# A change to a kernel

A Trainium2 kernel in Tile. Each change is traced through the code before it is run; then its result is given, and at the end why.

## The inputs

From the reference program:

~~~python
kernel_name = 'mk_conv_attn_hybrid_d4_conv_nhwc128_a96a21'
~~~

The reference program's inputs, by name, type and shape:

~~~text
x: float32 [4, 56, 56, 128]
L0_conv_ln1_w: float32 [128]
L0_conv_ln1_b: float32 [128]
L0_conv_w_qkv: float32 [128, 384]
L0_conv_b_qkv: float32 [384]
L0_conv_rpb: float32 [4, 49]
L0_conv_w_proj: float32 [128, 128]
L0_conv_b_proj: float32 [128]
L0_conv_ln2_w: float32 [128]
L0_conv_ln2_b: float32 [128]
L0_conv_w_fc1: float32 [128, 512]
L0_conv_b_fc1: float32 [512]
L0_conv_w_fc2: float32 [512, 128]
L0_conv_b_fc2: float32 [128]
L1_conv_Wf: float32 [128, 128]
L1_conv_bf: float32 [128]
L1_conv_Wi: float32 [128, 128]
L1_conv_bi: float32 [128]
L1_conv_Wd: float32 [128, 128]
L1_conv_bd: float32 [128]
L1_conv_A_real: float32 [64, 7, 7]
L1_conv_A_imag: float32 [64, 7, 7]
L1_conv_B_real: float32 [64, 7, 7]
L1_conv_B_imag: float32 [64, 7, 7]
L2_attn_Wq: float32 [128, 128]
L2_attn_bq: float32 [128]
L2_attn_Wk: float32 [128, 128]
L2_attn_bk: float32 [128]
L2_attn_Wv: float32 [128, 128]
L2_attn_bv: float32 [128]
L2_ffn_router_w: float32 [128, 8]
L2_ffn_router_b: float32 [8]
L2_ffn_expert_w: float32 [8, 128, 128]
L2_ffn_expert_b: float32 [8, 128]
L3_attn_rotation_params: float32 [16384]
L3_attn_entangle_params: float32 [16384]
L3_attn_Wq: float32 [128, 128]
L3_attn_Wk: float32 [128, 128]
L3_attn_Wv: float32 [128, 128]
L3_ffn_gate_w: float32 [64, 128]
L3_ffn_gate_b: float32 [64]
L3_ffn_weight1: float32 [64, 129, 512]
L3_ffn_weight2: float32 [64, 513, 128]
~~~

## The kernel

This version passes the check below. Parts that the changes do not touch are left out, as marked.

~~~python
from contextlib import ExitStack
import numpy as np
import concourse.bass as bass
import concourse.tile as tile
from concourse import mybir
from concourse.masks import make_identity
F32 = mybir.dt.float32
BF16 = mybir.dt.bfloat16
F16 = mybir.dt.float16
I32 = mybir.dt.int32
AF = mybir.ActivationFunctionType
ALU = mybir.AluOpType
# ... lines 13 to 15 left out
B, H, W, C = 4, 56, 56, 128
TOK = H * W
P = 2 * W
NT = TOK // P
GT = 4
NG = NT // GT
GW = GT * P
NH, HD = 4, 32
K7 = 7
WP = W + K7 - 1
KW = 8 * WP
# ... lines 27 to 31 left out
HALF = TOK // 2
NE = 8
EC, HID, KT = 64, 512, 8
HC = HID // 128
# ... lines 36 to 43 stand in the diff
    ("add_attention", -1),
    ("sums", 0),
    ("more_sums", 0),
    ("norm_ahead", 3),
# ... lines 48 to 106 left out
KK = 128
NK = -(-TOK // KK)
LK = TOK - (NK - 1) * KK
UT = 2
AHEAD = 4
# ... lines 112 to 115 left out
SPANS = [range(g, min(g + 2, NG)) for g in range(0, NG, 2)]
# ... lines 117 to 124 left out
class Env:
    def __init__(self, ctx, tc, ins, out):
        self.tc, self.nc, self.ins, self.out = tc, tc.nc, ins, out
        nc = self.nc
        pool = ctx.enter_context(tc.tile_pool(name="shared", bufs=1))
        self.x = [pool.tile([P, NT, C], F32, tag=f"x{b}", name=f"x{b}") for b in range(B)]
        self.ident = pool.tile([128, 128], F32, tag="ident", name="ident")
        make_identity(nc, self.ident)
        self.ones = pool.tile([128, 128], F32, tag="ones", name="ones")
        nc.gpsimd.memset(self.ones, 1.0)
        self.magic = pool.tile([128, NT], mybir.dt.int32, tag="magic", name="magic")
        nc.vector.memset(self.magic, 0x5F3759DF)
        self.exponent = pool.tile([128, NT], F32, tag="exponent", name="exponent")
        nc.gpsimd.memset(self.exponent, -0.5)
        self.eps = pool.tile([128, 1], F32, tag="eps", name="eps")
        nc.gpsimd.memset(self.eps, 1e-5)
        self.again = pool.tile([1, 1], mybir.dt.int32, tag="again", name="again")
        nc.vector.memset(self.again, 1)
        self.flip = 0
    def fetch(self, b, groups=None):
# ... lines 145 to 156 left out
    def load(self, pool, name, src):
# ... lines 158 to 186 left out
def neighbourhood_of_any_scores(env: Env):
    for b in range(B):
        env.fetch(b)
    with ExitStack() as ctx:
        tc, nc, ins = env.tc, env.nc, env.ins
        cp = ctx.enter_context(tc.tile_pool(name="a_const", bufs=1))
        dp = ctx.enter_context(tc.tile_pool(name="a_dram", bufs=1, space=DRAM))
        bp = ctx.enter_context(tc.tile_pool(name="a_big", bufs=1))
        sp = ctx.enter_context(tc.tile_pool(name="a_small", bufs=2))
# ... lines 196 to 213 left out
        spread = dp.tile([P, NH, KW], F32, tag="spread", name="spread")
# ... lines 215 to 428 left out
def neighbourhood_of_safe_scores(env: Env, f, work):
    with ExitStack() as ctx:
        tc, nc, ins = env.tc, env.nc, env.ins
        cp = ctx.enter_context(tc.tile_pool(name="n_const", bufs=1))
        bp = ctx.enter_context(tc.tile_pool(name="n_big", bufs=1))
        sp = ctx.enter_context(tc.tile_pool(name="n_small", bufs=3))
# ... lines 435 to 469 left out
        held = [{} for _ in range(n)]
# ... lines 471 to 561 left out
        def weights(i, half):
# ... lines 563 to 795 left out
def inverse_root(env, pool, var, into=None):
# ... lines 797 to 822 left out
class Flow:
    def __init__(self, env, ctx, inner=None):
        tc = self.tc = env.tc
        self.ps_scores = ctx.enter_context(tc.tile_pool(name="f_ps_s", bufs=2, space=PSUM))
        self.ps_sums = ctx.enter_context(tc.tile_pool(name="f_ps_o", bufs=2, space=PSUM))
        self.banks = ctx.enter_context(ExitStack())
        self.more_scores = self.banks.enter_context(tc.tile_pool(name="f_ps_s3", bufs=1, space=PSUM))
        self.psum = self.banks.enter_context(tc.tile_pool(name="f_ps", bufs=3, space=PSUM))
        self.score = 0
        self.small = (inner or ctx).enter_context(tc.tile_pool(name="f_small", bufs=2))
        self.const = (inner or ctx).enter_context(tc.tile_pool(name="f_const", bufs=1))
        self.work = (inner or ctx).enter_context(tc.tile_pool(name="f_work", bufs=2))
# ... lines 835 to 838 left out
    def to_pieces(self):
        self.banks.close()
        self.more_scores = None
        self.psum = self.banks.enter_context(
            self.tc.tile_pool(name="f_ps4", bufs=4, space=PSUM)
# ... lines 844 to 863 left out
class Recurrence:
    SIDES = [slice(i * C2, (i + 1) * C2) for i in range(2)]
    def __init__(self, env, ctx, late):
        self.env, self.is_late = env, late
        nc = env.nc
        cp = ctx.enter_context(env.tc.tile_pool(name="s_const", bufs=1, side="right"))
        self.gates_w = cp.tile([128, 3, C], F32, tag="gates_w", name="gates_w")
        self.gates_b = cp.tile([128, 4, 2], F32, tag="gates_b", name="gates_b")
        self.late = cp.tile([128, 1], F32, tag="late", name="late")
        self.group = cp.tile([128, C], F32, tag="group", name="group")
        self.half = cp.tile([128, 1], F32, tag="half", name="half")
        nc.gpsimd.memset(self.half, 0.5)
        self.tiny = cp.tile([128, 1], F32, tag="tiny", name="tiny")
        nc.gpsimd.memset(self.tiny, 1e-8)
        self.fa = cp.tile([128, 3, HALF], F32, tag="fa", name="fa")
        self.fb = cp.tile([128, 2, HALF], F32, tag="fb", name="fb")
        self.fa2 = self.fa[:, 2, :]
        self.taps = cp.tile([WAVES, 2, 2, C2], F32, tag="taps", name="taps")
        self.xT = cp.tile([128, TOK], F32, tag="xT", name="xT")
        self.parts = cp.tile([128, 21, UT * P], F32, tag="parts", name="parts")
        self.small = ctx.enter_context(env.tc.tile_pool(name="s_small", bufs=2, side="right"))
    def transforms(self, psum):
        nc, ins, n = self.env.nc, self.env.ins, HALF // 8
# ... lines 887 to 896 left out
        def load(c0):
# ... lines 898 to 901 left out
        early = range(0, 2 * n, n)
# ... lines 903 to 918 left out
        def products(c0):
            cols = slice(c0, c0 + n)
            waves, mag, _ = places(c0)
            if c0 not in early:
                load(c0)
            for i, out in enumerate((self.fa[:, 0:2], self.fb)):
                f_ps = psum.tile([128, 2, n], F32, tag="one", name="f_ps")
                for j in range(2):
                    for k, side in enumerate(self.SIDES):
                        nc.tensor.matmul(
                            f_ps[side, j, :], self.taps[:, i, j, :], waves[:, k, :],
                            start=True, stop=True,
                        )
                nc.scalar.copy(out[:, :, cols], f_ps)
            nc.scalar.activation(self.fa2[:, cols], self.fa[:, 0, cols], AF.Square)
            nc.scalar.activation(mag, self.fa[:, 1, cols], AF.Square)
# ... lines 935 to 957 left out
    def steps(self, b, psum):
        env, nc, sides = self.env, self.env.nc, self.SIDES
        sp, x, xT = self.small, env.x[b], self.xT
        held = {}
# ... lines 962 to 996 left out
        def unit(t0):
# ... lines 998 to 1008 left out
            def products(a, c):
                nc.vector.tensor_tensor(v["p1"], twice(a[:, 0]), c, ALU.mult)
                nc.vector.tensor_tensor(v["p2"], twice(a[:, 1]), c, ALU.mult)
# ... lines 1012 to 1015 left out
            def gate(i, out, func, scale=1.0):
# ... lines 1017 to 1125 left out
            back = {}
            def turned_back():
                back["y"] = y_ps = psum.tile([P, UT, 2, C], F32, tag="one", name="y_ps")
# ... lines 1129 to 1143 left out
            return {
# ... lines 1145 to 1161 left out
                "steps": lambda: products(fa, v["h"]),
# ... lines 1163 to 1178 left out
    def pieces(self, b, psum):
        tokens, mean, squares, root, normalise, units = self.steps(b, psum)
        out = tokens + [mean] + squares + [root] + normalise
        last = []
        for unit in units:
            unit["gates"] = lambda gates=[unit.pop(name) for name in self.GATES]: run_all(gates)
            out += [unit[name] for name in self.BEGIN] + last
            out += [step for name, step in unit.items() if name not in self.BEGIN + self.END]
            last = [unit[name] for name in self.END]
        return out + last
    def plan(self, psum, start, statistics, root_of_all):
        plan = {}
        def put(i, at, step):
            plan.setdefault((i, at), []).append(step)
        def put_all(table, i, steps):
            for period, at, name in table:
                put(i + period, at, steps[name])
        constants, parts = self.transforms(psum)
        put(1, 0, constants)
        for i, steps in enumerate(parts, 1):
            put_all(WAVES_AT, i, dict(zip(("products", "squared", "magnitudes", "scaled"), steps)))
# ... lines 1200 to 1204 left out
        for u, unit in enumerate(units):
            unit["statistics"] = lambda u=u: statistics(tiles_of(u))
            if unit is units[-1]:
                unit["statistics"] = lambda u=u: (statistics(tiles_of(u)), root_of_all())
            put_all(WORK, start + 2 + 2 * u, unit)
        return plan
# ... lines 1211 to 1218 stand in the diff
        self.experts = env.load(cp, "experts", ins["L2_ffn_expert_w"].rearrange("e d c -> d e c"))
        self.router = env.load(cp, "router", ins["L2_ffn_router_w"])
        expert_b = work.tile([128, GW], F32, tag="xnT_m", name="expert_b")[:NE, :C]
        nc.sync.dma_start(expert_b, ins["L2_ffn_expert_b"])
# ... lines 1223 to 1226 left out
        for i in range(2):
# ... lines 1228 to 1230 left out
            for e in range(4):
                nc.tensor.matmul(
                    bias[:, e * C : (e + 1) * C],
                    env.ident[:NE, 4 * i + e : 4 * i + e + 1].to_broadcast([NE, 128]), expert_b,
# ... lines 1235 to 1238 left out
        nc.tensor.matmul(sums[:, :NE], env.ones, self.router, start=True, stop=True)
        shift(self.router, sums[:, :NE], router_b)
        self.early = cp.tile([P, NE], F32, tag="early", name="early")
        for i in range(NE):
            nc.gpsimd.memset(self.early[:, i : i + 1], float(NE - i))
    def pieces(self, b, spans, places="m"):
        return [sum(self.parts(b, span, places), []) for span in spans]
    def front(self, b, span, held, rows):
        take, turns, (logits, top, _), _ = self.parts(b, span, "m", held, rows)
        return take + turns + [logits, top, self.second]
    def parts(self, b, span, places, image=None, rows=None):
        shared = places == "t" and span[0] == NG - 1
        env, nc, flow, sp = self.env, self.env.nc, self.flow, self.small
        x, n = env.x[b], len(span) * GT
        full = [P, n, NE]
        held = {"xnT": {}}
        take, norm = span_norms(env, sp, b, span, places, 1.0)
        def small(shape, name, bufs=None):
            most = (2 if places == "m" else 1) * GT
            t = sp.tile(
                [P, most] + shape[2:], F32, tag=f"{name}_{places}", name=name, bufs=bufs or 2
            )
            return t[:, :n]
        def over_experts(a):
            return a.unsqueeze(2).to_broadcast(full)
# ... lines 1264 to 1287 left out
        def logits():
            l_ps = flow.one([128, 512], "l_ps")
            for i in range(n):
                nc.tensor.matmul(
                    l_ps[:P, i * NE : (i + 1) * NE],
                    held["xnT"][span[i // GT]][:, i % GT * P : (i % GT + 1) * P],
# ... lines 1294 to 1296 left out
            logit = l_ps[:P, : n * NE].rearrange("p (t e) -> p t e", e=NE)
# ... lines 1298 to 1306 left out
        def gates():
            p, first = held["p"], held["top"]
            second = likeliest(held["rest"])
            held["gate"] = gate = small(full, "gate")
            nc.vector.tensor_tensor(gate, first, second, ALU.add)
            nc.vector.tensor_tensor(gate, gate, p, ALU.mult)
            total = small([P, n], "total", 1)
            nc.vector.tensor_reduce(total, gate, AX.X, ALU.add)
            nc.vector.reciprocal(total, total)
            nc.vector.tensor_tensor(gate, gate, over_experts(total), ALU.mult)
        def second():
            of = slice(span[0] * GT, span[0] * GT + n)
            chosen, gate = image["chosen"][:, :, of, :], image["gate"][:, :, of]
            nc.vector.tensor_copy(chosen[:, 0], held["top"])
            nc.vector.tensor_copy(chosen[:, 1], likeliest(held["rest"]))
            most = 2 * GT
            p = sp.tile([P, 2, most, NE], F32, tag="of_two", name="of_two", bufs=1)[:, :, :n]
            nc.vector.tensor_tensor(
                p, chosen, held["p"].unsqueeze(1).to_broadcast([P, 2, n, NE]), ALU.mult
            )
            nc.vector.tensor_reduce(gate, p, AX.X, ALU.add)
            total = small([P, n], "total", 1)
            nc.vector.tensor_tensor(total, gate[:, 0], gate[:, 1], ALU.add)
            nc.vector.reciprocal(total, total)
            nc.vector.tensor_tensor(
                gate, gate, total.unsqueeze(1).to_broadcast([P, 2, n]), ALU.mult
            )
# ... lines 1334 to 1340 stand in the diff
                    pool, tag = (flow.ps_scores, "s") if j == 1 else (flow.ps_sums, "o")
                    y_ps = pool.tile([P, 4, C], F32, tag=tag, name="y_ps")
                else:
                    y_ps = flow.one([P, 4, C], "y_ps")
# ... lines 1345 to 1348 left out
                if by_scalar:
                    for e in range(4):
                        at = 4 * i + e
                        nc.scalar.activation(
                            gated[:, at, :], y_ps[:, e, :], AF.Identity,
                            scale=gate[:, at : at + 1],
# ... lines 1355 to 1357 left out
                nc.vector.tensor_tensor(
                    gated[:, some, :], y_ps, gate[:, some].unsqueeze(2).to_broadcast([P, 4, C]),
# ... lines 1360 to 1362 left out
            for n in (4, 2, 1):
                by.tensor_tensor(
                    gated[:, :n, :], gated[:, :n, :], gated[:, n : 2 * n, :], ALU.add
                )
            by.tensor_tensor(x[:, g * GT + j, :], x[:, g * GT + j, :], gated[:, 0, :], ALU.add)
        return [
            [costing(1.8 * len(span), take)],
            sum([
                [costing(0.6, lambda g=g: tokens(g)), costing(0.6, lambda g=g: turned(g), True)]
                for g in span
            ], []),
            [costing(1.3, logits, True), costing(1.3, top), costing(1.8, gates)],
            sum([
                [costing(2.8, lambda g=g, j=j: all_experts(g, j), True) for j in range(GT)]
                for g in span
            ], []),
        ]
class SortedMixture:
    def __init__(self, env, ctx, flow, mixture, scratch):
        self.env, self.flow, self.mixture = env, flow, mixture
        nc = env.nc
# ... lines 1384 to 1390 stand in the diff
        self.experts = dp.tile([NE, 128, C], F32, tag="o_w", name="o_w")
        nc.sync.dma_start(self.experts.rearrange("e d c -> d e c"), mixture.experts)
        self.rings, self.turn, at = {}, {}, 0
        for name, n in (("got", 3), ("xs", 3), ("xsT", 2), ("w", 2), ("y", 2)):
# ... lines 1395 to 1403 left out
        self.places = counted([P, 128], "o_places", [[1, 128]], dtype=F16)
        self.ids = counted([P, NT], "o_ids", [[P, NT]], base=-HALF, by=1)
        self.starts = counted([P, NT - 3], "o_starts", [[128, NT - 3]])
        self.tiles = counted([1, SLOTS], "o_tiles", [[1, SLOTS]])
        own = counted([P, 1], "o_own", [[1, 1]], by=1)
        self.lower = counted([P, NE, NE], "o_lower", [[1, NE], [-1, NE]])
        nc.vector.tensor_scalar(self.lower, self.lower, 0.0, None, ALU.is_gt)
        self.before = cp.tile([P, P], BF16, tag="o_before", name="o_before")
# ... lines 1412 to 1414 left out
    def ring(self, name):
        turn = self.turn[name]
        self.turn[name] = (turn + 1) % len(self.rings[name])
        return self.rings[name][turn]
    def pieces(self, b):
        env, nc, flow, sp = self.env, self.env.nc, self.flow, self.small
        x = env.x[b]
        rows, given, out = self.rows[b], self.given[b], self.out[b]
        held = {}
        def small(shape, name, dtype=F32, bufs=1):
            return sp.tile(shape, dtype, tag=name, name=name, bufs=bufs)
        def begin():
            held["chosen"] = small([P, 2, NT, NE], "o_chosen", BF16)
            held["gate"] = small([P, 2, NT], "o_gate", bufs=2)
            held["slot"] = small([P, 2 * NT], "o_slot", I32, 2)
        front = [costing(0.1, begin)]
        for span in SPANS:
            front += self.mixture.front(b, span, held, rows)
        def ranks():
            both = small([P, NT * NE], "o_both", BF16)
            chosen = held["chosen"]
            nc.vector.tensor_tensor(
                both.rearrange("p (t e) -> p t e", e=NE), chosen[:, 0], chosen[:, 1], ALU.add
            )
            r_ps = flow.one([128, 512], "r_ps")
            n = NT * NE
# ... lines 1441 to 1447 stand in the diff
            nc.vector.memset(c[:, :pad], 0.0)
            nc.scalar.copy(a[:, pad:], r_ps[:P, n : 2 * n].rearrange("p (t e) -> p t e", e=NE))
            for by in (1, 2, 4, 8, 16):
                nc.vector.tensor_tensor(
# ... lines 1452 to 1458 stand in the diff
            )
            full = [P, NE, len(range(0, TOK, 128))]
            counts = two[0][:, : NE * full[2]].rearrange("p (e m) -> p e m", e=NE)
            nc.vector.tensor_tensor(
                counts, a[:, pad + NT - 1].unsqueeze(2).to_broadcast(full),
                self.starts.unsqueeze(1).to_broadcast(full), ALU.is_gt,
            )
            tiles = small([P, NE], "o_n")
            nc.vector.tensor_reduce(tiles, counts, AX.X, ALU.add)
            low = work[:, 4 * n : 4 * n + NE * NE].rearrange("p (e f) -> p e f", e=NE)
            nc.vector.tensor_tensor(
                low, self.lower, tiles.unsqueeze(1).to_broadcast([P, NE, NE]), ALU.mult
            )
            base = small([P, NE], "o_base")
            nc.vector.tensor_reduce(base, low, AX.X, ALU.add)
            nc.vector.scalar_tensor_tensor(
                rank, base.unsqueeze(1).to_broadcast([P, NT, NE]), 128.0, rank, ALU.mult, ALU.add
            )
            of = two[0].rearrange("p (k t e) -> p k t e", k=2, e=NE)
            nc.vector.tensor_tensor(
                of, chosen, rank.unsqueeze(1).to_broadcast([P, 2, NT, NE]), ALU.mult
            )
            slot = small([P, 2 * NT], "o_at")
            nc.vector.tensor_reduce(
                slot.rearrange("p (k t) -> p k t", k=2), of, AX.X, ALU.add
# ... lines 1484 to 1490 stand in the diff
            nc.vector.tensor_scalar(part, held["slot"], 7, None, ALU.logical_shift_right)
            nc.vector.tensor_copy(high, part)
            nc.vector.tensor_tensor(base[:1], base[:1], tiles[:1], ALU.add)
            full = [1, SLOTS, NE - 1]
            past = two[1][:1, : SLOTS * (NE - 1)].rearrange("p (s e) -> p s e", e=NE - 1)
            nc.vector.tensor_tensor(
                past, base[:1, : NE - 1].unsqueeze(1).to_broadcast(full),
                self.tiles.unsqueeze(2).to_broadcast(full), ALU.is_le,
            )
            expert = small([1, SLOTS], "o_expert")
            nc.vector.tensor_reduce(expert, past, AX.X, ALU.add)
            held["expert"] = small([1, SLOTS], "o_experts", I32)
            nc.vector.tensor_copy(held["expert"], expert)
        def whose(some):
# ... lines 1505 to 1515 stand in the diff
                )
                nc.tensor.matmul(
                    held["id_ps"][:, :64], low, high, start=i == 0, stop=i == 2 * NT - 1
                )
            if some[-1] == 2 * NT - 1:
                held["id"] = small([128, SLOTS], "o_id", I32)
                nc.vector.tensor_scalar(
                    held["id"], held["id_ps"][:, :SLOTS], float(HALF), None, ALU.add
                )
        def fetch(c):
# ... lines 1526 to 1538 stand in the diff
            for a in range(4):
                held["row"] = nc.sync.dma_start(
                    xs[32 * a : 32 * (a + 1), :].rearrange("p (f i) -> p f i", i=32),
                    squares[a][:, 8 * c : 8 * (c + 1), :],
                )
        def weights(c):
            last = held["row"]
            w = held["w", c] = self.ring("w").rearrange("p (j c) -> p j c", j=2)
            for j in range(2):
                at = 2 * c + j
                with env.tc.issue_after(last.ins):
                    e = nc.sync.value_load(
                        held["expert"][:, at : at + 1], min_val=0, max_val=NE - 1
# ... lines 1552 to 1555 left out
        def apply(c):
            xsT = self.ring("xsT")
            nc.vector.transpose(xsT, held.pop(("xs", c)))
            w = held.pop(("w", c))
            y_ps = flow.one([128, 2, C], "y_ps")
            for j in range(2):
                nc.tensor.matmul(
# ... lines 1563 to 1600 stand in the diff
        for i in range(n):
            piece = costing(0.0, lambda step=step, i=i: step(i), apart)
            piece.list = name + "_tiles" * apart
            at.append((start + (i + lag) * pace, rank, piece))
    at.sort(key=lambda one: one[:2])
    return [(when, piece) for when, _, piece in at]
def spread(start, end, pieces):
    due, total = costs(pieces)
    return [(start + (end - start) * at / total, piece) for at, piece in zip(due, pieces)]
def timed(total, *lists):
    return Timed(total, sorted(sum(lists, []), key=lambda one: one[0]))
# ... lines 1612 to 1614 left out
def listed(name, pieces):
    for piece in pieces:
        piece.list = name
    return pieces
# ... lines 1619 to 1625 left out
class Paced:
    def __init__(self, pieces):
        self.pieces, self.at = pieces, 0
        self.due, self.total = costs(pieces)
# ... lines 1630 to 1641 left out
class Timed(Paced):
    def __init__(self, total, pieces):
        self.pieces, self.at = [piece for _, piece in pieces], 0
        self.due, self.total = [when for when, _ in pieces], total
def span_norms(env, small, b, span, places, shift=0.0):
    nc, n, out = env.nc, len(span) * GT, {}
    def take():
        st = small.tile([P, n, 6], F32, tag=f"g_st{n}", name="g_st", bufs=1)
        for i in range(n):
# ... lines 1651 to 1657 stand in the diff
            nc.gpsimd.tensor_tensor(rs, var, env.exponent[:P, :n], ALU.pow)
        out["off"] = off = small.tile([P, n], F32, tag=f"g_off{n}_{places}", name="g_off")
        nc.vector.scalar_tensor_tensor(off, mean2, -0.5, rs, ALU.mult, ALU.mult)
        if shift:
            nc.vector.tensor_scalar(off, off, shift, None, ALU.add)
    return take, out
def normal(env, work, tag, b, g, norm, span, shared=False):
    xn = work.tile([P, GT, C], F32, tag=f"xn_{tag}", name="xn", bufs=1)
    for j in range(GT):
        i = span.index(g) * GT + j
# ... lines 1668 to 1678 left out
class FarAttention:
    def __init__(self, env, ctx, flow, work):
        self.env, self.flow, self.work = env, flow, work
        nc, ins = env.nc, env.ins
        self.cp = cp = ctx.enter_context(env.tc.tile_pool(name="d_const", bufs=1, side="right"))
        self.small = ctx.enter_context(env.tc.tile_pool(name="d_small", bufs=2, side="right"))
        self.inner = ctx.enter_context(ExitStack())
        self.held = [
            stack.enter_context(env.tc.tile_pool(name=name, bufs=1, side="right"))
            for stack, name in ((ctx, "d_outer"), (self.inner, "d_inner"))
        ]
        norm = work.tile([128, GW], F32, tag="xnT_m", name="norm")[:, : 2 * 129]
        norm = norm.rearrange("p (i c) -> p i c", i=2)
        nc.sync.dma_start(norm, ins["norm_channels"])
        self.norm = cp.tile([128, 2, 128], BF16, tag="norm16", name="norm16")
        nc.vector.tensor_copy(self.norm, norm[:, :, :128])
        self.one = cp.tile([128, 2, 1], F32, tag="one16", name="one16")
        nc.vector.tensor_copy(self.one, norm[:, :, 128:129])
        self.q_w = cp.tile([128, NR, 32], F32, tag="q_w", name="q_w")
        self.k_w = cp.tile([128, 32], F32, tag="k_w", name="k_w")
        nc.gpsimd.memset(self.q_w, 0.0)
        nc.gpsimd.memset(self.k_w, 0.0)
        self.far = cp.tile([128, 1], F32, tag="far", name="far")
        self.half = cp.tile([128, 1], F32, tag="half", name="half")
        n = B * NG * (NR * NC + 1)
        self.found = cp.tile([128, n], F32, tag="found", name="found")
        nc.gpsimd.memset(self.found, 0.0)
        self.most, self.sums = 0, n
    def weights(self):
        env, nc, flow, cp, ins = self.env, self.env.nc, self.flow, self.cp, self.env.ins
# ... lines 1709 to 1743 left out
    def image(self, b, spans, places="d"):
        env, nc, flow, sp = self.env, self.env.nc, self.flow, self.small
        x = env.x[b]
        held = {"q": {}}
# ... lines 1748 to 1763 left out
        def products(g):
            square = self.work.tile([128, C * GT], F32, tag=f"xn_{places}", name="square", bufs=1)
            square = square.bitcast(BF16)
            k_square = sp.tile([128, LW], BF16, tag=f"square_{places}", name="k_square", bufs=1)
            n, step = (P, P) if g < NG - 1 else (LW, LP)
            q_ps, k_ps = flow.one([128, 512], "q_ps"), flow.one([128, 512], "k_ps")
            nc.tensor.matmul(
                q_ps[:, :GW], self.q_w.rearrange("p r d -> p (r d)"), held["xnT"],
                start=True, stop=True,
            )
            for r in range(NR):
                nc.tensor.matmul(
                    k_ps[32 * r : 32 * (r + 1), :n], self.k_w,
                    held["xnT"][:, r * step : r * step + n], start=True, stop=True,
                )
            held["q"][g] = q = pool.tile([128, GW], BF16, tag=f"q_near{g}", name="q_near")
            held["raw"] = raw = (
                (q, square[:, :GW], q_ps),
                (held["k"][:, g * P : g * P + n], k_square[:, :n], k_ps),
            )
            for out, squares, ps in raw:
                found = ps[:, : out.shape[1]]
                nc.scalar.activation(squares, found, AF.Square)
                nc.scalar.copy(out, found)
# ... lines 1788 to 1794 left out
        def bounds(g, c, parts, by="both"):
# ... lines 1796 to 1860 left out
    def decide(self):
        env, nc, sp = self.env, self.env.nc, self.small
# ... lines 1863 to 1866 left out
        far = sp.tile([128, 2], F32, tag="is_far", name="is_far")
# ... lines 1868 to 1877 left out
class Attention:
    def __init__(self, env, ctx, flow, soft):
        self.env, self.flow, self.soft = env, flow, soft
        self.minus_k2 = {}
        nc, ins = env.nc, env.ins
        big = ctx.enter_context(env.tc.tile_pool(name="t_big", bufs=1))
        self.keep = big.tile([KK, NK, C], F32, tag="keep", name="keep")
        self.xnT = big.tile([128, NK * KK], F32, tag="xnT", name="xnT")
        cp, ps = flow.const, flow.psum
        self.w_out = {}
        if soft is not None:
            self.w_out["s"] = soft["w_out"]
        self.minus = cp.tile([128, 128], F32, tag="minus1", name="minus1")
        nc.gpsimd.memset(self.minus, -1.0 / C)
    def kernel_weights(self):
        env, cp, ps, held = self.env, self.flow.const, self.flow.psum, {}
        ins = env.ins
# ... lines 1895 to 1910 left out
        env, nc, flow = self.env, self.env.nc, self.flow
# ... lines 1912 to 1943 left out
        nc, flow = self.env.nc, self.flow
# ... lines 1945 to 1962 left out
    def weights(self, kind, b, k, z):
        nc, flow = self.env.nc, self.flow
# ... lines 1965 to 1983 left out
        env, nc, flow = self.env, self.env.nc, self.flow
# ... lines 1985 to 1998 left out
    def run(self, mains, first, background, trail):
        nc, flow = self.env.nc, self.flow
# ... lines 2001 to 2015 left out
        early = AHEAD + 6
# ... lines 2017 to 2073 left out
def product(env, pool, psum, name, a, c, scale=1.0):
# ... lines 2075 to 2080 left out
def value_weights(env, pool, psum, w, bias=None):
# ... lines 2082 to 2093 left out
class ExpertChoice:
    def __init__(self, env, ctx, flow):
        self.env, self.flow = env, flow
        nc, ins = env.nc, env.ins
        cp = ctx.enter_context(env.tc.tile_pool(name="e_const", bufs=1, side="right"))
        self.work = ctx.enter_context(env.tc.tile_pool(name="e_work", bufs=2, side="right"))
# ... lines 2100 to 2114 left out
        self.small = ctx.enter_context(env.tc.tile_pool(name="e_small", bufs=2, side="right"))
        dp = ctx.enter_context(env.tc.tile_pool(name="e_dram", bufs=1, space=DRAM))
# ... lines 2117 to 2122 left out
    def weights(self, pool, units):
# ... lines 2124 to 2126 left out
    def pieces(self, b, places="d"):
        steps = self.steps(b, places, [range(NG)])
        first = [costing(1.8, lambda g=g: steps["statistics"](g)) for g in range(NG)]
        first.append(costing(3.0, lambda: steps["root"](range(NG))))
        first.append(costing(0.1, lambda: steps["store"](range(NG))))
        for g in range(NG):
            for cost, name, apart in (
                (0.5, "tokens", False), (0.5, "turned", True), (1.4, "logits", True)
            ):
                first.append(costing(cost, lambda name=name, g=g: steps[name](g), apart))
        return first + [
            costing(5.0, steps["choose"]), costing(5.0, steps["marked"]),
            *[costing(0.7, lambda g=g: steps["weighed"](g)) for g in range(NG)],
            costing(0.1, steps["gather"]), costing(1.0, steps["pooled"], True),
        ]
    def steps(self, b, places, norms_of):
        env, nc, flow = self.env, self.env.nc, self.flow
        sp, x = self.small, env.x[b]
# ... lines 2145 to 2147 left out
        held, last = {}, len(places) > 1
        span = range(NG)
# ... lines 2150 to 2183 left out
        def store(groups):
            of = slice(groups[0] * GT, (groups[-1] + 1) * GT)
            rows_of = self.rows[b].rearrange("(t p) c -> p t c", p=P)
            nc.sync.dma_start(rows_of[:, of, :C], x[:, of, :])
            nc.sync.dma_start(rows_of[:, of, C : C + 1], rs[:, of].unsqueeze(2))
        KH = KT // 2
        halves = [(slice(i * EC, (i + 1) * EC), slice(i * KH, (i + 1) * KH)) for i in range(2)]
        by = nc.vector if last else nc.gpsimd
        def choose():
# ... lines 2193 to 2196 left out
            held["got"] = got = sp.tile([2 * EC, KH, C + 1], F32, tag="c_got", name="c_got", bufs=1)
# ... lines 2198 to 2225 left out
        def gather():
            got, share = held["got"], held["share"]
# ... lines 2228 to 2250 left out
    def experts(self, ctx, pool, units, others=()):
        env, nc, flow = self.env, self.env.nc, self.flow
        self.at = units
        self.late = ctx.enter_context(env.tc.tile_pool(name="e_late", bufs=2))
# ... lines 2255 to 2338 left out
        env, nc, flow = self.env, self.env.nc, self.flow
# ... lines 2340 to 2415 left out
def normalised_transposed(env, xnT, b, small, work, psum, keep=None):
# ... lines 2417 to 2430 left out
def softmax_of_any_scores(env: Env):
    with ExitStack() as ctx:
        tc, nc, ins = env.tc, env.nc, env.ins
        cp = ctx.enter_context(tc.tile_pool(name="g_const", bufs=1))
        bp = ctx.enter_context(tc.tile_pool(name="g_big", bufs=1))
        sp = ctx.enter_context(tc.tile_pool(name="g_small", bufs=2))
# ... lines 2437 to 2553 left out
def folded_weights(env: Env, ctx):
    tc, nc, ins = env.tc, env.nc, env.ins
# ... lines 2556 to 2567 left out
    with (
        tc.tile_pool(name="w_setup", bufs=1) as up,
        tc.tile_pool(name="w_ps", bufs=2, space=PSUM) as ps,
# ... lines 2571 to 2673 left out
def layers_of_safe_scores(env: Env, f, soft):
    with ExitStack() as ctx:
        tc = env.tc
        right, mixing = ExitStack(), ExitStack()
        recurrence = Recurrence(env, right, True)
        first = {}
        def work(psum, free):
# ... lines 2681 to 2683 left out
        neighbourhood_of_safe_scores(env, f, work)
        inner = ctx.enter_context(ExitStack())
        flow = Flow(env, ctx, inner)
# ... lines 2687 to 2690 left out
        held = {}
        def background(i):
            lists, out, after = [], None, lambda: None
            if i == 0:
# ... lines 2695 to 2697 left out
                lists = [pieces, second[:half]]
            elif i == 1:
                half = len(held["second"]) // 2
                pieces, out = both(held["second"][half:], 2)
                lists = [pieces, recurrence.pieces(3, flow.psum)]
# ... lines 2703 to 2736 stand in the diff
            groups, mean, add, bounds = held["far"].image(b, [range(NG)])
            return (
                listed("far", sum(groups, [])), listed("far", [mean] + add),
                listed("bounds", bounds),
            )
        def chosen(b):
            return listed("far", held["choice"].pieces(b))
        def to_mixture():
            right.close()
# ... lines 2746 to 2752 stand in the diff
            run_all(far.weights())
        def trail(i):
            if i < B - 1:
                return None
            spans = [range(g, g + 1) for g in range(NG)]
            mixture, held["last"] = held["mixture"].pieces(i, spans, "t"), held["far"].image(i, spans, "t")
            held["tails"] = [m + g for m, g in zip(mixture, held["last"][0])]
            return held["tails"]
        attention.run([("s", b) for b in range(B)], first["out"], background, trail)
        inner.close()
        choice, far = held["choice"], held["far"]
        _, mean, add, bounds = held["last"]
        halves = [
            (lambda by="both", g=g, c=c, parts=parts: bounds[g * (NC + 1) + c](parts, by))
# ... lines 2767 to 2770 left out
        def beside(by, n):
            for _ in range(n):
                halves.pop(0)(by)
# ... lines 2774 to 2778 left out
        ):
            *tail, products, with_norms = held["tails"][-1]
# ... lines 2781 to 2784 left out
            mixing.close()
            far.inner.close()
            more = ctx.enter_context(tc.tile_pool(name="e_more", bufs=UNITS))
            choice.weights(more, range(UNITS))
            mean()
            early, late = range(3), range(3, NG)
            of = choice.steps(B - 1, "dm", [early, late])
# ... lines 2792 to 2795 left out
            for g in early:
# ... lines 2797 to 2799 left out
            of["root"](early)
# ... lines 2801 to 2831 left out
    for which, pieces in enumerate(lists):
# ... lines 2833 to 2835 left out
def layers_of_any_scores(env: Env):
    neighbourhood_of_any_scores(env)
    with ExitStack() as ctx:
        recurrence = Recurrence(env, ctx, False)
        psum = ctx.enter_context(env.tc.tile_pool(name="s_ps", bufs=4, space=PSUM))
# ... lines 2841 to 2845 left out
    with ExitStack() as ctx:
        with ExitStack() as inner:
# ... lines 2848 to 2850 left out
            work = inner.enter_context(env.tc.tile_pool(name="m_work", bufs=2, side="right"))
            mixture = Mixture(env, inner, flow, work)
# ... lines 2853 to 2863 left out
        choice = ExpertChoice(env, ctx, flow)
# ... lines 2865 to 2872 left out
        env = Env(ctx, tc, ins, out)
# ... lines 2874 to 2884 left out
    ins = {
        k: nc.dram_tensor(f"in_{k}", a.shape, mybir.dt.from_np(a.dtype), kind="ExternalInput").ap()
        for k, a in arrays.items()
    }
# ... lines 2889 to 2893 left out
~~~

## The check

Each version is built for the chip and then run in the instruction-level simulator with its race detector on. The run must end, and the outputs must be finite and agree with the reference within bounds. A version can fail by a data race, a semaphore race, a deadlock, NaN or inf, wrong values, a read of memory that it has not written, or a refusal by the build. The simulator fills memory that was never written with NaN and refuses most reads of bytes that still belong to an earlier tile. Tile gives a tile its slot at its first write; tiles of one tag take their slots in the order in which the code first writes them, while other ready work may be reordered; a deadlock over slots is found when the kernel is built.

## Change 1, to the kernel above

~~~diff
--- before.py
+++ after.py
@@ -36,8 +36,6 @@
 ET = 4
 NQ = EC // ET
 SLOTS = 2 * TOK // 128 + NE - 1
-PLAN = 290, (0, 55), (60, 3.0), (62, 145), (178, 3.4), (155, 4.2)
-LAST = 400, (0, 3.2), (8, 80), (86, 3.4), (212, 2.9), (10, 72), (112, 95), (305, 56)
 PERIOD = (
     ("exp_table", 1),
     ("mlp_hidden", -2),
@@ -1211,8 +1209,8 @@
 def tiles_of(u):
     return [k * NT // 2 + u * UT + t for k in range(2) for t in range(UT)]
 class Mixture:
-    def __init__(self, env, ctx, flow, work, gated=2):
-        self.env, self.flow, self.work, self.gated = env, flow, work, gated
+    def __init__(self, env, ctx, flow, work):
+        self.env, self.flow, self.work = env, flow, work
         nc, ins = env.nc, env.ins
         cp = ctx.enter_context(env.tc.tile_pool(name="m_const", bufs=1, side="right"))
         self.small = ctx.enter_context(env.tc.tile_pool(name="m_small", bufs=2, side="right"))
@@ -1334,7 +1332,7 @@
         self.second = costing(2.2, second)
         def all_experts(g, j):
             gate = held["gate"][:, span.index(g) * GT + j, :]
-            gated = sp.tile([P, NE, C], F32, tag="gated", name="gated", bufs=self.gated)
+            gated = sp.tile([P, NE, C], F32, tag="gated", name="gated")
             by_scalar = shared and j % 2
             for i in range(2):
                 if by_scalar:
@@ -1384,7 +1382,7 @@
         cp = ctx.enter_context(env.tc.tile_pool(name="o_const", bufs=1, side="right"))
         self.small = ctx.enter_context(env.tc.tile_pool(name="o_small", bufs=1, side="right"))
         dp = ctx.enter_context(env.tc.tile_pool(name="o_dram", bufs=1, space=DRAM))
-        images = range(B - 1)
+        images = range(2)
         self.rows = [dp.tile([TOK, C], F32, tag=f"o_x{b}", name=f"o_x{b}") for b in images]
         self.given = [dp.tile([SLOTS * 128, C], F32, tag=f"o_g{b}", name=f"o_g{b}") for b in images]
         self.out = [dp.tile([SLOTS * 128, C], F32, tag=f"o_y{b}", name=f"o_y{b}") for b in images]
@@ -1441,7 +1439,7 @@
             nc.tensor.matmul(r_ps[:P, :n], self.before, both, start=True, stop=True)
             nc.tensor.matmul(r_ps[:P, n : 2 * n], self.ones, both, start=True, stop=True)
             pad = 16
-            work = self.mixture.small.tile([P, NE * C], F32, tag="gated", name="o_sums", bufs=1)
+            work = self.mixture.small.tile([P, NE * C], F32, tag="gated", name="o_sums")
             two = [work[:, i * 2 * n : (i + 1) * 2 * n] for i in range(2)]
             a, c = (t[:, : (pad + NT) * NE].rearrange("p (t e) -> p t e", e=NE) for t in two)
             nc.vector.memset(a[:, :pad], 0.0)
@@ -1452,7 +1450,8 @@
                     c[:, pad:], a[:, pad:], a[:, pad - by : pad + NT - by], ALU.add
                 )
                 a, c = c, a
-            rank = small([P, NT, NE], "o_rank")
+            rank = self.mixture.small.tile([P, NE * C], F32, tag="gated", name="o_rank")[:, :n]
+            rank = rank.rearrange("p (t e) -> p t e", e=NE)
             nc.vector.tensor_tensor(
                 rank, r_ps[:P, :n].rearrange("p (t e) -> p t e", e=NE),
                 a[:, pad - 1 : pad + NT - 1], ALU.add,
@@ -1484,7 +1483,7 @@
             )
             nc.vector.tensor_copy(held["slot"], slot)
             held["low"] = low = small([P, 2 * NT], "o_lowf")
-            held["high"] = high = small([P, 2 * NT], "o_highf")
+            held["high"] = high = slot
             part = small([P, 2 * NT], "o_part", I32)
             nc.vector.tensor_scalar(part, held["slot"], 127, None, ALU.bitwise_and)
             nc.vector.tensor_copy(low, part)
@@ -1505,11 +1504,11 @@
             for i in some:
                 if i == 0:
                     held["id_ps"] = flow.one([128, 512], "id_ps")
-                low = small([P, 128], "o_low1", F16, 3)
+                low = small([P, 128], "o_low1", F16, 2)
                 nc.vector.tensor_scalar(
                     low, self.places, held["low"][:, i : i + 1], None, ALU.is_equal
                 )
-                high = small([P, 64], "o_high1", F16, 3)
+                high = small([P, 64], "o_high1", F16, 2)
                 nc.vector.tensor_scalar(
                     high, self.places[:, :64], held["high"][:, i : i + 1],
                     self.ids[:, i % NT : i % NT + 1], ALU.is_equal, ALU.mult,
@@ -1526,13 +1525,17 @@
             got = self.ring("got").rearrange("p (j c) -> p j c", j=2)
             for j in range(2):
                 at = 2 * c + j
-                nc.gpsimd.indirect_dma_start(
+                held["gathered"] = nc.gpsimd.indirect_dma_start(
                     got[:, j, :], None, rows,
                     bass.IndirectOffsetOnAxis(ap=held["id"][:, at : at + 1], axis=0),
                 )
-            nc.sync.dma_start(
-                given.rearrange("(s p) c -> p s c", p=128)[:, 2 * c : 2 * c + 2, :], got
-            )
+            held["got", c] = got
+        def keep(c):
+            with env.tc.issue_after(held["gathered"].ins):
+                nc.gpsimd.dma_start(
+                    given.rearrange("(s p) c -> p s c", p=128)[:, 2 * c : 2 * c + 2, :],
+                    held.pop(("got", c)),
+                )
         def load(c):
             xs = held["xs", c] = self.ring("xs")
             squares = given.rearrange("(f k) (a i) -> a k f i", k=32, i=32)
@@ -1563,38 +1566,45 @@
                     y_ps[:, j, :], xsT[:, j * 128 : (j + 1) * 128], w[:, j, :],
                     start=True, stop=True,
                 )
-            y = self.ring("y").rearrange("p (j c) -> p j c", j=2)
+            held["y", c] = y = self.ring("y").rearrange("p (j c) -> p j c", j=2)
             nc.scalar.copy(y, y_ps)
+        def store(c):
             nc.sync.dma_start(
-                out.rearrange("(s p) c -> p s c", p=128)[:, 2 * c : 2 * c + 2, :], y
+                out.rearrange("(s p) c -> p s c", p=128)[:, 2 * c : 2 * c + 2, :],
+                held.pop(("y", c)),
             )
         def bring(t):
-            back = held["back", t] = small([P, 2, C], "o_back", bufs=3)
+            back = held["back", t] = self.ring("got")[:P].rearrange("p (k c) -> p k c", k=2)
             for k in range(2):
                 at = k * NT + t
-                nc.gpsimd.indirect_dma_start(
+                held["brought"] = nc.gpsimd.indirect_dma_start(
                     back[:, k, :], None, out,
                     bass.IndirectOffsetOnAxis(ap=held["slot"][:, at : at + 1], axis=0),
                 )
         def put(t):
             back = held.pop(("back", t))
-            for k in range(2):
-                nc.vector.scalar_tensor_tensor(
-                    x[:, t, :], back[:, k, :], held["gate"][:, k, t : t + 1], x[:, t, :],
-                    ALU.mult, ALU.add,
-                )
-        def there(start, pace, lead=8):
+            with env.tc.issue_after(held["brought"].ins):
+                nc.gpsimd.tensor_tensor(
+                    back, back,
+                    held["gate"][:, :, t : t + 1].to_broadcast([P, 2, C]), ALU.mult,
+                )
+                for k in range(2):
+                    nc.gpsimd.tensor_tensor(x[:, t, :], x[:, t, :], back[:, k, :], ALU.add)
+        def gathered(start, pace):
+            return placed(
+                start, pace, SLOTS // 2, [(0, fetch, False), (2, keep, False)], "sorted"
+            )
+        def products(start, pace):
             return placed(start, pace, SLOTS // 2, [
-                (lead, lambda c: apply(c), True), (lead - 2, weights, False),
-                (lead - 3, load, False), (0, fetch, False),
+                (4, store, False), (3, apply, True), (1, weights, False), (0, load, False),
             ], "sorted")
         def back(start, pace):
-            return placed(start, pace, NT, [(3, put, False), (0, bring, False)], "sorted")
+            return placed(start, pace, NT, [(0, bring, False), (2, put, False)], "sorted")
         n = 14
         front += [costing(3.0, ranks, True)] + [
             costing(2.6, lambda i=i: whose(range(i, i + n)), True) for i in range(0, 2 * NT, n)
         ]
-        return listed("mixture", front), there, back
+        return listed("mixture", front), gathered, products, back
 def placed(start, pace, n, steps, name):
     at = []
     for rank, (lag, step, apart) in enumerate(steps):
@@ -1651,7 +1661,7 @@
             nc.vector.bn_stats(st[:, i, :], env.x[b][:, span[0] * GT + i, :])
         mean2, var = moments(env, small, f"g{n}", st)
         out["rs"] = rs = small.tile([P, n], F32, tag=f"g_rs{n}_{places}", name="g_rs")
-        if n > GT:
+        if n > GT or span[-1] < NG - 1:
             inverse_root(env, small, var, rs)
         else:
             nc.vector.tensor_scalar(var, var, 1e-5, None, ALU.add)
@@ -2703,34 +2713,34 @@
                 after = to_mixture
             elif i == 2:
                 pieces, out = both([], 3)
-                front0, there0, back0 = held["sorted"].pieces(0)
-                front1, there1, held["back"] = held["sorted"].pieces(1)
+                front0, gathered0, products0, back0 = held["sorted"].pieces(0)
+                front1, gathered1, *held["sorted"] = held["sorted"].pieces(1)
                 lists = timed(
-                    PLAN[0],
-                    spread(0, 0.9 * PLAN[0], pieces),
-                    spread(*PLAN[1], front0), there0(*PLAN[2]),
-                    spread(*PLAN[3], front1), back0(*PLAN[4]), there1(*PLAN[5]),
+                    268,
+                    spread(0, 240, pieces), spread(0, 45, front0), gathered0(47, 2.5),
+                    spread(48, 112, front1), gathered1(119, 2.5), products0(130, 2.6),
+                    back0(192, 2.6),
                 )
                 return lists, out, after
             else:
-                front2, there2, back2 = held["sorted"].pieces(2)
-                far0, add0, bounds0 = mixed(0)
-                far1, add1, bounds1 = mixed(1)
-                far2, add2, bounds2 = mixed(2)
-                lists = timed(
-                    LAST[0],
-                    held["back"](*LAST[1]), spread(*LAST[2], front2), there2(*LAST[3]),
-                    back2(*LAST[4]),
-                    *[
-                        spread(start, start + 35, far)
-                        + spread(start + 36, start + 75, add + chosen(b))
-                        + spread(start + 36, start + 36 + length, bounds)
-                        for b, (start, length, far, add, bounds) in enumerate((
-                            (*LAST[5], far0, add0, bounds0), (*LAST[6], far1, add1, bounds1),
-                            (*LAST[7], far2, add2, bounds2),
-                        ))
-                    ],
-                )
+                products1, back1 = held["sorted"]
+                mixture2 = sum(held["mixture"].pieces(2, SPANS), [])
+                lists = [
+                    products1(5, 2.6), back1(90, 2.6), spread(0, 190, listed("mixture", mixture2))
+                ]
+                for b, far_at, choice_at, bounds_to in (
+                    (0, 12, 175, 165), (1, 178, 255, 310), (2, 312, 400, 486)
+                ):
+                    far, add, bounds = mixed(b)
+                    choice = chosen(b)
+                    early = len(choice) - NG - 4
+                    lists += [
+                        spread(far_at, far_at + 38, far),
+                        spread(far_at + 38, far_at + 75, add + choice[:early]),
+                        spread(choice_at, choice_at + 30, choice[early:]),
+                        spread(far_at + 40, bounds_to, bounds),
+                    ]
+                lists = timed(486, *lists)
                 return lists, None, after
             return sum(lists, []), out, after
         def mixed(b):
@@ -2746,7 +2756,7 @@
             flow.to_pieces()
             held["choice"] = ExpertChoice(env, right, flow)
             held["far"] = far = FarAttention(env, right, flow, held["choice"].work)
-            held["mixture"] = Mixture(env, mixing, flow, held["choice"].work, 1)
+            held["mixture"] = Mixture(env, mixing, flow, held["choice"].work)
             held["sorted"] = SortedMixture(
                 env, mixing, flow, held["mixture"], held["choice"].taken[1]
             )
~~~

### Trace

1. Hunks in order.
- PLAN and LAST are removed; literal times replace them.
- `Mixture` loses `gated`; tag "gated" returns to the pool's bufs=2.
- `images = range(2)`: the DRAM tiles o_x, o_g and o_y exist for b = 0 and 1.
- `ranks`: the o_sums tile loses bufs=1, `rank` moves to tag "gated", and `high` aliases `slot` (tag o_at).
- `whose`: o_low1 and o_high1 go from 3 buffers to 2.
- `fetch` is split into `fetch` and `keep`. `keep` is on the GpSimd queue, writes `given` and reads ring "got" (3 entries).
- `apply` is split into `apply` and `store`. `store` is on the sync queue, writes `out` and reads ring "y" (2 entries).
- `bring` takes ring "got" in place of tag o_back; `put` moves from Vector to GpSimd.
- `there` becomes `gathered` and `products`, and the lags change.
- `span_norms`: a four-tile span before the last group uses `inverse_root`.
- `background` for i == 2 and for the last main gets new times; image 2 uses the dense mixture.

2. Do the views in `ranks` fit? NT = 3136/112 = 28, n = 224, and `work` has 1024 columns. `two` covers 0..895, and `low` covers 896..959. `a` and `c` need 44*8 = 352 of 448 columns. `past` needs 56*7 = 392. `rank` is the second "gated" tile, alive together with `work`, and two slots serve two tiles. This closes.

3. Does `high = slot` lose data? `nc.vector.tensor_copy(held["slot"], slot)` reads the float slots first. `nc.vector.tensor_copy(high, part)` then overwrites them, and the printed lines read `slot` no more. Image 1 asks for o_at in front1, which starts at 48; front0 ends by 45, so all readers of image 0's `high` come earlier. This closes.

4. Space. "gated" gains 4096 bytes per partition. Removed are o_back 3*1024 = 3072, o_rank 896, o_highf 224, one o_low1 of 256 and one o_high1 of 128, together 4576. For these tags the net is below zero, before padding. This closes.

5. Ring "got" in `gathered`. `fetch(c)` falls at start + 2.5c and `keep(c)` at start + 2.5(c + 2). At trip 0 slot 0 is filled. At trip 2 slot 2 is filled, then `keep(0)` reads slot 0. At trip 3 slot 0 is refilled after that. The last trip is `fetch(27)` at 114.5 and `keep(27)` at 119.5. gathered1 begins at 119, so its first fetch takes entry 28 mod 3 = 1 while `keep(27)` still reads entry 0. Its second fetch, at 121.5, takes entry 2, and the third comes after `keep(27)`. gathered1 ends at 119 + 29*2.5 = 191.5, before the first bring at 192. In `back`, bring(t+2) precedes put(t) and bring(t+3) follows it, so three entries suffice.

6. Rings in `products`. At trip t the order is store(t-4), apply(t-3), weights(t-1), load(t). Ring xs: load(3) follows apply(0), three entries. Ring w: weights(2) follows apply(0), two entries. Ring y: store(0) precedes apply(1). `held["row"]` is set by load(0) before weights(0). All close.

7. Can single-buffered tiles of image 1 form a cycle? o_id of image 1 is first written near 109 to 112, while `fetch(27)` of image 0 reads o_id at 114.5. o_experts of image 1 is written near 96, and weights of image 0 run to 130 + 28*2.6 = 202.8. The image 1 writes wait. The image 0 readers need `given`, the rings and their own ids; nothing among them needs image 1's id or experts. Ring "got" is taken by image 0 before image 1. Other ready work may pass the blocked writes, so no cycle is visible.

8. Are the GpSimd operands in `put` legal? `back`, `gate` and `x` are all SBUF; partitions 0..111 match `[:P]`. `x` comes back from `tensor_tensor` over [P, C]. The Trainium skill's GPSIMD engine page says a Pool instruction reading partitions that another core wrote in the preceding one needs a wait. Here each core reads its own partitions, and Tile adds waits. This closes.

9. Does `load` follow `keep`? products0 starts at 130, and the last `keep` of image 0 is at 119.5. `squares[a][:, 8 * c : 8 * (c + 1), :]` covers rows 256c..256c+255, which `keep(c)` wrote. For image 1 `keep(27)` is at 191.5 and its products run in the next main. This closes.

10. Does every `store` of image 0 precede `bring`? Lines: `back0(192, 2.6)`, `products0(130, 2.6)` and `(4, store, False)`. With SLOTS//2 = 28, store(c) falls at 130 + 2.6(c + 4):
- store(0) at 140.4
- store(19) at 189.8
- store(20) at 192.4
- store(27) at 210.6

bring(0) is at 192, bring(1) at 194.6 and bring(7) at 210.2. `timed` sorts all lists by time, so bring(0) is traced after only stores 0..19, that is rows 0..5119 of `out`. Rows 5120..7167 are not stored. Through bring(7) at least chunk 27 is missing.

11. Does a token need the missing rows? `bring` gathers `out` at `held["slot"]`, which is the expert's base tile times 128 plus its rank. The two choices of 3136 tokens fill 6272 rows, so at least 1152 picks lie at row 5120 or above. They belong to the last experts in base order. Tile 0 holds 224 picks over eight experts, so for ordinary data some land there, though a late expert's own early ranks come first. Expert 7 with about 784 picks occupies seven tiles near the end of the used range, and its first picks, from the first tokens, already lie near row 5500 or above. So tile 0 picks reach chunk 21 or later.

12. Could dependency tracking save it? Tile orders a read against writes traced before it. A later store is ordered after the read, as write after read. Nothing makes bring(0) wait for store(21). The o_y0 tile is used only for image 0 and has no earlier writer in the printed lines.

13. The passing code had `there0` at 60, pace 3.0, lag 8: its last apply, with the store, is at 60 + 35*3 = 165, before back0 at 178. For image 1 here, the last store is at 5 + 31*2.6 = 85.6 and back1 is at 90. Only image 0 is out of order. The body of `run` is left out, but `Timed` keeps the sorted list.

14. What does the early read bring? The unwritten rows of o_y0 are filled with NaN. The indirect DMA copies them to `back`, `put` multiplies by the gate, and `x[:, t, :]` becomes NaN. Reporting as an unwritten read is the near alternative. No race is met, because the accesses are ordered, only in the wrong order.

15. Weighing. The rings, aliases, space and slots close. The certain fault is that bring 0..7 of image 0 is traced before stores 20..27. It holds on every schedule, because trace order fixes the dependency. The forecast is NaN in image 0's residual, with a reported read of unwritten memory as second choice.

Verdict before the run: it produces NaN or inf (chance of passing: 8 in 100).

### Result

The version produced NaN or inf.

~~~text
NonfiniteError: o_y0_11385 has 896 nan elements, 6.25% of the runs that the gather moves
~~~

## Trying a fix

Step 10 found it: `o_y0_11385` is image 0's `out`, and `back0(192, 2.6)` begins before `store(27)` at 210.6. The 896 elements are seven rows of 128, 6.25% of 112 rows. Bring 0 must follow that store, with `put(27)` still inside 268. Image 1 already complies.

~~~diff
--- before.py
+++ after.py
@@ -2720,5 +2720,5 @@
                     spread(0, 240, pieces), spread(0, 45, front0), gathered0(47, 2.5),
                     spread(48, 112, front1), gathered1(119, 2.5), products0(130, 2.6),
-                    back0(192, 2.6),
+                    back0(212, 1.9),
                 )
                 return lists, out, after
~~~

Bring 0 at 212 now follows `store(27)` at 210.6, so each gather is ordered after every store of image 0. `put(27)` falls at 212 + 29 * 1.9 = 267.1, below 268 and before the next main reads image 0. The ring order of three entries and all space totals stay the same. The denser end places more GpSimd work beside the attention, and a value or race fault hidden by the NaN remains possible, but none shows in the printed lines. Chance of passing: 88 in 100.

The patched version passed the check.

The pass confirms that moving `back0` behind the last store removes the unwritten read; the patched version was not run on a chip. The patch cures the fault. That the pieces are traced in the order of their placed times, and that all of them are traced before the next main, rests on the body of `run`, which is left out. The patch gives up the overlap of the first brings with the last stores, and packs the brings and puts closer, at 1.9 in place of 2.6. Starting `products0` earlier, still behind each `keep`, is another place to mend.

## Why change 1 failed

The deciding rule is that every store into `out` must come, in program order, before the first gather that can need its rows. The placed times in the code set that order; the message confirms the unwritten rows. Before the change, `apply` held the store itself, and its last trip came before `back0`.

A chip would be harmed too: those rows would hold whatever DRAM held before, and the wrong values would be added to `x` (not run on a chip).

The trace in hindsight. The forecast was right, by the real cause. Step 10 decided it, with step 12 closing the escape.

One wording is false. Step 15, "bring 0..7 of image 0 is traced before stores 20..27": only `bring(0)` precedes all eight. `bring(1)` at 194.6 follows `store(20)` at 192.4, and `bring(7)` at 210.2 precedes only `store(27)`. Step 7's "Ring "got" is taken by image 0 before image 1" holds for the fetches alone: the brings of image 0, from 192, take the ring after all the fetches of image 1.

Step 11 rested on guessed router balance ("about 784 picks", "near row 5500"); the NaN rows settle that an early gather did reach unstored rows. Step 14's NaN in `x` was not reached: the message already stops at `o_y0`. Step 7's doubt about slots is settled by the patched version, which was built and passed.

To carry over. When a kernel's pieces are placed by hand-written times and a store is given its own lag, compute the time of the last store and compare it with the first gather from the same DRAM tile, because Tile orders a read only behind writes that come before it in program order.
